# A change to a kernel

A Trainium2 kernel in raw Bass. Each change is traced through the code before it is run; then its result is given, and at the end why.

## The inputs

The reference program's inputs, by name, type and shape:

~~~text
x: float32 [4, 256, 256]
fside_BxSxS_0: float32 [4, 256, 256]
cond_512: float32 [4, 64]
L0_cond_w: float32 [256]
L0_cond_u: float32 [256]
L0_attn_Wq: float32 [2048, 256]
L0_attn_bq: float32 [2048]
L0_attn_Wk: float32 [512, 256]
L0_attn_bk: float32 [512]
L0_attn_Wv: float32 [512, 256]
L0_attn_bv: float32 [512]
L0_attn_Wo: float32 [256, 2048]
L0_attn_bo: float32 [256]
L0_attn_key_weights: float32 [32]
L0_cond2_w: float32 [256]
L0_cond2_u: float32 [256]
L0_ffn_gate_w: float32 [8, 256]
L0_ffn_w_gate: float32 [8, 256, 176]
L0_ffn_w_up: float32 [8, 256, 176]
L0_ffn_w_down: float32 [8, 176, 256]
L0_ffn_shgate_w: float32 [256]
L0_ffn_shw_gate: float32 [256, 352]
L0_ffn_shw_up: float32 [256, 352]
L0_ffn_shw_down: float32 [352, 256]
L1_cond_w: float32 [256]
L1_cond_u: float32 [256]
L1_attn_w1: float32 [320, 256]
L1_attn_b1: float32 [320]
L1_attn_conv_w: float32 [320, 320, 4]
L1_attn_conv_b: float32 [320]
L1_attn_wa: float32 [320, 320]
L1_attn_ba: float32 [320]
L1_attn_wx: float32 [320, 320]
L1_attn_bx: float32 [320]
L1_attn_lam: float32 [320]
L1_attn_w2: float32 [256, 320]
L1_attn_b2: float32 [256]
L1_cond2_w: float32 [256]
L1_cond2_u: float32 [256]
L1_ffn_wg: float32 [256, 8]
L1_ffn_fc1_w: float32 [8, 256, 1024]
L1_ffn_fc1_b: float32 [8, 1024]
L1_ffn_fc2_w: float32 [8, 1024, 256]
L1_ffn_fc2_b: float32 [8, 256]
L2_cond_w: float32 [256]
L2_cond_u: float32 [256]
L2_attn_Wq: float32 [256, 2048]
L2_attn_Wk: float32 [256, 2048]
L2_attn_Wv: float32 [256, 2048]
L2_attn_Wo: float32 [2048, 256]
L2_attn_bo: float32 [256]
L2_cond2_w: float32 [256]
L2_cond2_u: float32 [256]
L2_ffn_weight: float32 [256, 256]
L2_ffn_scale_weight: float32 [256]
L2_ffn_bias: float32 [256]
L3_cond_w: float32 [256]
L3_cond_u: float32 [256]
L3_attn_time_decay: float32 [256]
L3_attn_time_first: float32 [256]
L3_attn_time_mix_k: float32 [1, 1, 256]
L3_attn_time_mix_v: float32 [1, 1, 256]
L3_attn_time_mix_r: float32 [1, 1, 256]
L3_attn_Wk: float32 [256, 256]
L3_attn_Wv: float32 [256, 256]
L3_attn_Wr: float32 [256, 256]
L3_attn_Wo: float32 [256, 256]
L3_cond2_w: float32 [256]
L3_cond2_u: float32 [256]
L3_ffn_gate_w: float32 [8, 256]
L3_ffn_w_gate: float32 [8, 256, 176]
L3_ffn_w_up: float32 [8, 256, 176]
L3_ffn_w_down: float32 [8, 176, 256]
L3_ffn_sw_gate: float32 [256, 704]
L3_ffn_sw_up: float32 [256, 704]
L3_ffn_sw_down: float32 [704, 256]
L3_ffn_shared_gate_w: float32 [256, 1]
~~~

## The kernel

This version passes the check below. Parts that the changes do not touch are left out, as marked.

~~~python
from contextlib import ExitStack
import numpy as np
import concourse.bass as bass
from concourse import mybir
P = 128
NB, T, C = 4, 256, 256
NT = NB * T
CH = C // P
HALF = NT // 2
NL = 8
NP = CH * NB
HALF_FIRST = (0, 1, 4, 5, 2, 3, 6, 7)
# ... lines 13 to 15 left out
NE, EH = 8, 176
L0_SH, L3_SH = 352, 704
R1, TAPS = 320, 4
FF, CAP = 1024, 256
# ... lines 20 to 40 left out
class Steps:
    def __init__(self, eng, sem):
        self.eng, self.sem, self.base, self.n = eng, sem, 0, 0
    def mark(self, ins):
        self.n += 1
        return ins.then_inc(self.sem, 1)
    def wait(self):
        self.eng.wait_ge(self.sem, self.base + self.n)
    def link(self, ins):
        self.mark(ins)
        self.wait()
# ... lines 52 to 57 left out
def build_program(nc, io):
    outer = ExitStack()
    def sem(name):
        return outer.enter_context(nc.semaphore(name))
    def keep(name, shape, dt=F32):
        return outer.enter_context(nc.sbuf_tensor(name, shape, dt))
    xT = keep("xT", [P, CH, NT])
    xin = keep("xin", [P, CH, NT])
# ... lines 66 to 70 left out
    gain = keep("gain", [P, NB])
    mod = keep("mod", [P, 3, CH, NT])
# ... lines 73 to 77 left out
    terms = keep("terms", [P, 2, 2, T])
    sums = keep("sums", [P, 2, 2, T])
# ... lines 80 to 82 left out
    uk_ready = sem("uk_ready")
    euk_ready = sem("euk_ready")
# ... lines 85 to 96 left out
    dstep, astep, pstep = steps["dve"], steps["act"], steps["pool"]
# ... lines 98 to 102 left out
    def part(x, i):
        return x[:, :, :].rearrange("p c t -> p (c t)")[:, ds(i * T, T)]
    def turn_of(l, i):
        if l < 2:
            return NP * l + HALF_FIRST.index(i)
        group = next(g for g in TOGETHER if l in g)
        return NP * group[0] + len(group) * i + l - group[0]
    def piece_scan(dve, l, i, k, step):
        if step == 0:
            dve.tensor_scalar(uk[:, k, :], part(fside, i), vec("u", NP * l + i), 30.0, ALU.add, ALU.min).then_inc(uk_ready, 1)
            return
        dec = decay[:, ds(NP * l + i, 1)]
        kind, src = ((0, ekv), (1, ek))[(step - 1) // 2]
        if step % 2:
            dve.tensor_tensor_scan(scans[:, k, kind, 0, :], dec.to_broadcast([P, T]), part(src, i), 0.0, ALU.mult, ALU.add)
            return
        ins = dve.tensor_tensor_scan(scans[:, k, kind, 1, 0:T - 1][:, ::-1], part(src, i)[:, 1:T][:, ::-1],
# ... lines 120 to 123 left out
        for step in range(5):
            piece_scan(dve, l, i, k, step)
    def piece_act(act, l, i, k):
        act.wait_ge(uk_ready, turn_of(l, i) + 1)
        act.activation(terms[:, k, 1, :], uk[:, k, :], ACT.Exp).then_inc(euk_ready, 1)
    def piece_sum(pool, l, i, k, step):
        if step == 0:
            pool.wait_ge(euk_ready, turn_of(l, i) + 1)
            pool.wait_ge(scans_ready, turn_of(l, i) + 1)
            pstep.mark(pool.tensor_tensor(sums[:, k, :, :], scans[:, k, :, 0, :], scans[:, k, :, 1, :], ALU.add))
        elif step == 1:
            pstep.mark(pool.tensor_tensor(terms[:, k, 0, :], terms[:, k, 1, :], part(fside, i), ALU.mult))
        else:
            pstep.wait()
            pool.tensor_tensor(sums[:, k, :, :], sums[:, k, :, :], terms[:, k, :, :], ALU.add).then_inc(sums_ready, 1)
    def piece_pool(pool, l, i, k):
        for step in range(3):
            piece_sum(pool, l, i, k, step)
    PIECE_POOL_STEPS = 2
    def piece_quotient(dve, l, i, k, step):
# ... lines 144 to 161 stand in the diff
        pool.tensor_tensor(terms[:, k, 0, :], terms[:, k, 1, :], part(fside, i), ALU.mult).then_inc(bonus_ready, 1)
    def first_total(pe, p, total):
        k = p % 2
        pe.wait_ge(scans_ready, p + 1)
        pe.matmul(total, ident[:, :], scans[:, k, :, 0, :], start=True, stop=False)
        pe.matmul(total, ident[:, :], scans[:, k, :, 1, :], start=False, stop=False)
        pe.wait_ge(bonus_ready, p + 1)
        pe.matmul(total, ident[:, :], terms[:, k, :, :], start=False, stop=True).then_inc(sums_ready, 1)
    def first_scans(dve, p):
        for step in range(1, 5):
            piece_scan(dve, 0, HALF_FIRST[p], p % 2, step)
    def first_quotient(dve, p, total):
        i, k = HALF_FIRST[p], p % 2
        den = sums[:, k, 1, :]
        dve.wait_ge(sums_ready, p + 1)
        dstep.mark(dve.tensor_scalar(den, total[:, T:2 * T], 1e-8, None, ALU.max))
        if p + 2 < NP:
            piece_scan(dve, 0, HALF_FIRST[p + 2], k, 0)
        dstep.wait()
        dstep.link(dve.reciprocal(den, den))
        dstep.mark(dve.tensor_tensor(part(mod[:, 0], i), total[:, 0:T], den, ALU.mult))
    def block_dve(dve, l):
        for i in range(NP):
# ... lines 185 to 187 left out
        piece_finish(dve, l, NP - 1, (NP - 1) % 2)
    def block_act(act, l):
        for i in range(NP):
            piece_act(act, l, i, i % 2)
    def block_pool(pool, l):
        for i in range(NP):
# ... lines 194 to 203 left out
    def condition_half(dve, l, sig, h):
        dve.wait_ge(sig_ready, 2 * l + h + 1)
        for b in (2 * h, 2 * h + 1):
            c = slice(b * T, (b + 1) * T)
            ins = dve.scalar_tensor_tensor(out=xin[:, :, c], in0=sig[:, :, c], scalar=gain[:, b:b + 1],
                                           in1=mod[:, l % 3, :, c], op0=ALU.mult, op1=ALU.mult)
        ins.then_inc(xin_ready, 1)
    def quarter(x, n):
        return x[:, n % 2, n // 2 * HALF:(n // 2 + 1) * HALF]
    def quarter_act(act, l, n):
        act.activation(quarter(xin, n), quarter(xT, n), ACT.Sigmoid).then_inc(sig_ready, 1)
    def added_act(act, l, n):
        act.wait_ge(x_added, ADDED[l - 1] + n + 1)
        quarter_act(act, l, n)
    def quarter_dve(dve, l, n):
# ... lines 219 to 225 stand in the diff
    chosen_dram = nc.dram_tensor("chosen_out_scratch", (2 * NT, C), F32, kind="Internal").ap()
    chosen_zeroed = sem("chosen_zeroed")
    l0_weights = ExitStack()
    wkvq = l0_weights.enter_context(nc.sbuf_tensor("wkvq", [P, 512 + 1024], F32))
    ps_s = l0_weights.enter_context(nc.psum_tensor("ps_s", [P, 2, 1024], F32))
    totals = [ps_s[:, k, 0:HALF] for k in range(2)]
    w_early, w_late = sem("w_kv_q0_q1"), sem("w_q2_q3")
    EARLY = 1024
    FIRST_PIECES = 5
    def stage_first():
        with ExitStack() as st:
# ... lines 237 to 274 left out
            def _(act):
# ... lines 276 to 278 left out
                astep.link(act.activation(wexp[:, 0, :], vecs[:, 0:2 * NL], ACT.Exp))
                act.activation(wexp[:, 1, :], wexp[:, 0, :], ACT.Exp, scale=-1.0).then_inc(s_wexp, 1)
                def bound_exp(h):
                    act.wait_ge(s_fmin, h + 1)
                    act.activation(parts(ek)[h], parts(fmin)[h], ACT.Exp).then_inc(s_ek, 1)
                bound_exp(0)
                bound_exp(1)
                for p in range(FIRST_PIECES):
                    if p == 2:
                        bound_exp(2)
                    if p == FIRST_PIECES - 1:
                        act.wait_ge(s_x, 16)
                        condition_act(act, xin)
                    piece_act(act, 0, HALF_FIRST[p], p % 2)
            @block.vector
            def _(dve):
# ... lines 295 to 333 left out
                dstep.wait()
                condition_half(dve, 0, xin, 0)
    stage_first()
    def stage_l0_attn(l):
# ... lines 338 to 341 left out
        with ExitStack() as st:
            def sb(name, shape, dt=F32):
                return st.enter_context(nc.sbuf_tensor(name, shape, dt))
# ... lines 345 to 409 left out
            def next_piece(p):
                return l + 1, HALF_FIRST[p], p % 2
# ... lines 412 to 513 left out
            def _(act):
                def evac(n, what):
# ... lines 516 to 590 left out
            def _(dve):
                def rope_first(h, what, step):
# ... lines 593 to 606 left out
                    else:
                        dstep.wait()
                        out = kr[:, 0, 2 * h:2 * h + 2, :].rearrange("p b t -> p (b t)") if k else qr[:, 0, columns]
                        dve.tensor_tensor(out, a, b, ALU.add).then_inc(s["rope_done"], 1)
                def rope_sin(n, what):
# ... lines 612 to 618 left out
                    dstep.mark(dve.tensor_tensor(heads(t2[:, :], NB), heads(swapped, NB), sinb, ALU.mult))
                def rope_add(n, what):
                    dstep.wait()
# ... lines 622 to 632 left out
                def max_rows(g):
                    dve.wait_ge(s["s_ready"], g + 1)
                    for i in range(4):
                        view, m = scores(g)[i // 2][:, i % 2, :], mask[:, 0:T] if i < 2 else mask[:, P:T]
                        ins = dve.tensor_tensor_reduce(out=view, in0=view, in1=m, scale=-1.0, scalar=-NEG, op0=ALU.add,
# ... lines 638 to 652 left out
                for p in range(FIRST_PIECES, NP):
# ... lines 654 to 658 left out
                first_quotient(dve, NP - 1, totals[(NP - 1) % 2])
                dstep.wait()
# ... lines 661 to 665 left out
                for c in range(L0_PAIRS):
                    for u in range(NU):
# ... lines 668 to 689 left out
                            rope_add(c + 1, 0)
                        if c < LAST and u == 13:
                            rope_sin(c + 1, "k")
                        if c < LAST and u == 14:
                            rope_add(c + 1, "k")
                        if u in (0, 3) and c:
                            for step in (0, 1, 2) if u == 0 else (3, 4):
# ... lines 697 to 705 stand in the diff
                        if u == 15:
                            piece_finish(dve, *next_piece(2 * c))
                        if c == LAST and u in (12, 13):
                            for step in (0, 1, 2) if u == 12 else (3, 4):
                                piece_scan(dve, *next_piece(NP - 1), step)
                recip(ALL - 1)
                piece_finish(dve, *next_piece(NP - 1))
# ... lines 713 to 717 left out
            def _(pe):
                def item(n, what):
# ... lines 720 to 732 left out
                    if what[0] == "v":
                        for t in range(NB):
                            for k in range(CH):
                                ins = pe.matmul(ps[:, t * P:(t + 1) * P],
                                                xin[:, k, h * HALF + t * P:h * HALF + t * P + P], wv[:, k, :],
                                                start=(k == 0), stop=(k == CH - 1))
                    else:
                        w = wk if what[0] == "k" else wq[:, int(what[1])]
                        for k in range(CH):
                            ins = pe.matmul(ps[:, :], w[:, k, :], xin[:, k, h * HALF:(h + 1) * HALF],
# ... lines 743 to 751 left out
                def score(g):
# ... lines 753 to 756 left out
                    elif b == 0:
# ... lines 758 to 851 left out
    def route_act(act, lt, n):
        act.wait_ge(sub_ready, n)
        act.activation(lt[:, 1, :, :], lt[:, 1, :, :], ACT.Exp).then_inc(exp_ready, 1)
    def route_dve(dve, lt, one, rank, n):
        bc = lambda v: v.unsqueeze(2).to_broadcast([P, 8, NE])
        dstep.link(dve.tensor_reduce(one[:, 2, :], lt[:, 0, :, :], AX_X, ALU.max))
        dve.tensor_tensor(lt[:, 1, :, :], lt[:, 0, :, :], bc(one[:, 2, :]), ALU.subtract).then_inc(sub_ready, 1)
# ... lines 859 to 876 left out
    def stage_moe(l, name):
        NE_CH = EH * NE // P
        NCH = NE_CH + -(-(L0_SH if name == "L0" else L3_SH) // P)
        more = l + 1 < NL
        with ExitStack() as st:
            def sb(n, shape, dt=F32):
                return st.enter_context(nc.sbuf_tensor(name + n, shape, dt))
# ... lines 884 to 895 left out
            rowsb = sig
            act_g = sb("actg", [P, 2, HALF])
            hid = sb("hid", [P, NCH, NT])
            ps_y = st.enter_context(nc.psum_tensor(name + "ps_y", [P, CH, 2, HALF], F32))
# ... lines 900 to 903 left out
            def after(eng, n, count):
                if count > 0:
                    eng.wait_ge(s[n], moe_left[n] + count)
# ... lines 907 to 909 left out
            def _(sp):
# ... lines 911 to 925 left out
                else:
                    for n in range(4):
                        sp.wait_ge(x_added, ADDED[l] + n + 1)
                        sp.dma_start(quarter(io["yT"], n), quarter(xT, n)).then_inc(stored, 16)
                    sp.wait_ge(stored, 64)
            @block.gpsimd
            def _(pool):
                def weigh(ch, which):
                    after(pool, "prod_ready", 2 * ch + 2)
                    pool.tensor_tensor(hid[:, ch, :], hid[:, ch, :], rowsb[:, which, :], ALU.mult).then_inc(s["hid_ready"], 1)
                for ch in range(NCH):
                    if more and ch % 2 == 0:
                        piece_pool(pool, l + 1, ch // 2, ch // 2 % 2)
                    if not more:
                        if ch == 0:
                            after(pool, "rows_ready", 1)
                        weigh(ch, 0 if ch < NE_CH else 1)
                if more:
                    piece_pool(pool, l + 1, NP - 1, (NP - 1) % 2)
            @block.scalar
            def _(act):
                def gu_split(ch):
                    after(act, f"gu{ch % 2}", 16 * (ch // 2) + 16)
                    after(act, "gu_done", 2 * ch - 2)
                    act.activation(wgu_hi[:, ch % 2, :], wgu[:, ch % 2, :], ACT.Identity).then_inc(s["gu_hi"], 1)
                def dn_split(ch):
                    k = ch % 2
                    after(act, f"dn{k}", 16 * (ch // 2) + 16)
                    after(act, "hid_ready", ch + 1)
                    after(act, "down_done", ch - 1)
                    if ch == 1:
                        after(act, "gu_done", 2 * NCH)
                    act.activation(wdn_hi[:, k, :], wdn[:, k, :], ACT.Identity)
                    for h in range(2):
                        half = slice(h * HALF, (h + 1) * HALF)
                        act.activation(hid_hi[:, k, half], hid[:, ch, half], ACT.Identity).then_inc(s["dn_hi"], 1)
                quarter_act(act, l, 3)
                for h in range(2):
                    act.wait_ge(xin_ready, 2 * l + 1 + h)
                    act.activation(half_of(xin_hi, h), half_of(xin, h), ACT.Identity).then_inc(s["x_hi"], 1)
                gu_split(0)
                route_act(act, lt, l // 6 * 2 + 1)
                after(act, "router_done", 1)
                logits = ps_y[:, 0, 0, 0:8 * (NE + 1)].rearrange("p (t e) -> p t e", t=8)
                act.activation(wide[:, 1, :, :], logits[:, :, NE:NE + 1].to_broadcast([P, 8, P]),
                               ACT.Sigmoid).then_inc(s["shared_ready"], 1)
                for ch in range(NCH):
                    for h in range(2):
                        if h == 0 and ch + 1 < NCH:
                            gu_split(ch + 1)
                        after(act, "gu_done", 2 * ch + h + 1)
                        after(act, "prod_ready", 2 * ch + h - 1)
                        act.activation(act_g[:, h, :], ps_g[:, h, :], ACT.Silu).then_inc(s["silu_done"], 1)
                        if more and ch % 2 == 0 and h == 0:
                            piece_act(act, l + 1, ch // 2, ch // 2 % 2)
                        if (ch, h) == (1, 1):
                            after(act, "rows_done", 1)
                            for j in range(2):
                                ins = act.activation(rowsb[:, j, :], ps_y[:, j, :, :].rearrange("p a t -> p (a t)"),
                                                     ACT.Identity)
                            ins.then_inc(s["rows_ready"], 1)
                for ch in range(1, NCH):
                    dn_split(ch)
                    if more and ch == 2:
                        piece_act(act, l + 1, NP - 1, (NP - 1) % 2)
                if more:
# ... lines 992 to 995 left out
            def _(dve):
                def gu_split(ch):
                    k = ch % 2
                    after(dve, "gu_hi", ch + 1)
                    dve.tensor_tensor(wgu_lo[:, k, :], wgu[:, k, :], wgu_hi[:, k, :], ALU.subtract).then_inc(s["gu_lo"], 1)
                def dn_split(ch):
                    k = ch % 2
                    for h in range(2):
                        half = slice(h * HALF, (h + 1) * HALF)
                        after(dve, "dn_hi", 2 * ch + h - 1)
                        if h == 0:
                            dve.tensor_tensor(wdn_lo[:, k, :], wdn[:, k, :], wdn_hi[:, k, :], ALU.subtract)
                        dve.tensor_tensor(hid_lo[:, k, half], hid[:, ch, half], hid_hi[:, k, half],
                                          ALU.subtract).then_inc(s["dn_lo"], 1)
# ... lines 1010 to 1017 stand in the diff
                            piece_scan(dve, l + 1, i, i % 2, step)
                def quotient_steps(i, steps):
                    if more and i >= 0:
                        for step in steps:
                            piece_quotient(dve, l + 1, i, i % 2, step)
                quarter_dve(dve, l, 2)
                quarter_dve(dve, l, 3)
                for h in range(2):
                    after(dve, "x_hi", h + 1)
                    dve.tensor_tensor(half_of(xin_lo, h), half_of(xin, h), half_of(xin_hi, h),
                                      ALU.subtract).then_inc(s["x_lo"], 1)
                gu_split(0)
                after(dve, "router_done", 1)
                after(dve, "ld_gate", 32)
                logits = ps_y[:, 0, 0, 0:8 * (NE + 1)].rearrange("p (t e) -> p t e", t=8)
# ... lines 1033 to 1045 left out
                for ch in range(NCH):
                    i = ch // 2
                    for h in range(2):
                        if h == 0 and ch + 1 < NCH:
                            gu_split(ch + 1)
                        after(dve, "silu_done", 2 * ch + h + 1)
                        dve.tensor_tensor(hid[:, ch, h * HALF:(h + 1) * HALF], act_g[:, h, :], ps_u[:, h, :],
                                          ALU.mult).then_inc(s["prod_ready"], 1)
                        if more and h == 1 and ch >= 2:
                            weigh(ch - 2)
                        if i < NP - 1:
                            if ch % 2 == 0:
                                scan_steps(i, ((1, 2), (3, 4))[h])
                            elif h == 0 and i < NP - 2:
# ... lines 1060 to 1086 stand in the diff
                    dve.tensor_tensor(x, x, ps_y[:, n % 2, n // 2, :], ALU.add).then_inc(x_added, 1)
                    if more and n >= 2:
                        quarter_dve(dve, l + 1, n - 2)
            @block.tensor
            def _(pe):
                unread_products(pe, ps_y[:, 1, 1, :], 4)
                after(pe, "ld_gate", 32)
                pe.wait_ge(xin_ready, 2 * l + 2)
                for t in range(8):
                    for k in range(CH):
                        ins = pe.matmul(ps_y[:, 0, 0, t * (NE + 1):(t + 1) * (NE + 1)], xin[:, k, t * P:(t + 1) * P],
                                        wgate[:, k, :], start=(k == 0), stop=(k == CH - 1))
                ins.then_inc(s["router_done"], 1)
                def gate_up(ch):
                    k = ch % 2
                    after(pe, "gu_lo", ch + 1)
                    for h in range(2):
                        after(pe, "prod_ready", 2 * ch + h - 1)
                        if ch == 0:
                            after(pe, "x_lo", h + 1)
# ... lines 1107 to 1112 left out
                def rows():
                    after(pe, "comb_ready", 1)
                    after(pe, "shared_ready", 1)
                    for j in range(2):
                        for t in range(8):
                            ins = pe.transpose(ps_y[:, j, t // 4, t % 4 * P:t % 4 * P + P], wide[:, j, t, :], ident[:, :])
                    ins.then_inc(s["rows_done"], 1)
                def down(ch):
                    k = ch % 2
                    if ch == 0:
                        after(pe, "rows_ready", 1)
# ... lines 1124 to 1130 stand in the diff
                        for m in range(CH):
                            for j, (w, x) in enumerate(terms):
                                ins = pe.matmul(ps_y[:, m, h, :], w[:, k, m * P:(m + 1) * P], x[:, h * HALF:(h + 1) * HALF],
                                                start=(ch == 0), stop=(ch == NCH - 1 and j == 2))
                            if ch == NCH - 1:
                                ins.then_inc(s["down_done"], 1)
                    if ch < NCH - 1:
                        ins.then_inc(s["down_done"], 1)
                for ch in range(NCH):
                    gate_up(ch)
                    if ch == 1:
                        rows()
                for ch in range(NCH):
                    if ch == 1:
                        after(pe, "silu_done", 2 * NCH)
                        unread_products(pe, ps_g[:, 0, :], 2)
                    down(ch)
                if more:
                    unread_products(pe, ps_g[:, 0, :], 2)
            left = {n: 1 for n in ("router_done", "shared_ready", "comb_ready", "rows_done", "rows_ready")}
            left.update(ld_gate=32, gu_done=2 * NCH, silu_done=2 * NCH, prod_ready=2 * NCH, hid_ready=NCH, down_done=NCH + 3)
            left.update(x_hi=2, x_lo=2, gu_hi=NCH, gu_lo=NCH, dn_hi=2 * NCH - 2, dn_lo=2 * NCH - 2)
            for k in range(2):
                left[f"gu{k}"] = left[f"dn{k}"] = 16 * len(range(k, NCH, 2))
            for n in moe_left:
                moe_left[n] += left[n]
    def stage_l1_attn(l):
        TP = T + 6
        RC = 3
        rows = (P, P, R1 - 2 * P)
        with ExitStack() as st:
            def sb(n, shape, dt=F32):
                return st.enter_context(nc.sbuf_tensor("R_" + n, shape, dt))
# ... lines 1164 to 1166 left out
            hid = sb("hid", [P, CH, NB, TP])
# ... lines 1168 to 1175 left out
            names = ("ld_conv ld_gate ld_w2 zeroed done evac lam_ln "
# ... lines 1177 to 1191 left out
            def _(pool):
                pstep.mark(pool.memset(zeros[:, :], 0.0))
                pool.memset(hid[:, :, :, :], 0.0)
# ... lines 1195 to 1199 left out
            def _(act):
                quarter_act(act, l, 3)
                astep.link(act.activation(lam[:, 0, :], vecs[:, VEC["lam"][0]:VEC["lam"][0] + RC], ACT.Abs))
                astep.link(act.activation(lam[:, 1, :], lam[:, 0, :], ACT.Exp, scale=-1.0))
                act.activation(lam[:, 2, :], lam[:, 1, :], ACT.Ln, bias=1.0).then_inc(s["lam_ln"], 1)
                act.wait_ge(s["zeroed"], 1)
                pair = lambda x: x.rearrange("p (b t) -> p b t", b=2)
                def first(h):
                    for f in range(RC):
                        g = 3 * h + f
                        act.wait_ge(s["done"], g + 1)
                        if f < 2:
                            ins = act.activation(hid[:, f, 2 * h:2 * h + 2, 3:3 + T], pair(ps[:, g, :]), ACT.Silu, bias=vec("b1", f))
                        else:
                            act.activation(hid2[0:64, 2 * h:2 * h + 2, 3:3 + T], pair(ps[0:64, g, :]), ACT.Silu,
# ... lines 1215 to 1217 left out
                        ins.then_inc(s["evac"], 1)
                def convolved(h, f):
                    g, n = G_CONV[h] + f, rows[f]
                    act.wait_ge(s["done"], g + 1)
                    act.activation(conv[0:n, f, h512(h)], ps[0:n, g % 8, :], ACT.Identity,
                                   bias=vec("convb", f)[0:n, :]).then_inc(s["evac"], 1)
                def gates(h, j):
                    dst, b = ((rec, "ba"), (inp, "bx"))[j]
                    for f in range(RC):
                        g, n = G_GATE[h] + RC * j + f, rows[f]
                        act.wait_ge(s["done"], g + 1)
                        act.activation(dst[0:n, f, h512(h)], ps[0:n, g % 8, :], ACT.Sigmoid,
                                       bias=vec(b, f)[0:n, :]).then_inc(s["evac"], 1)
                def powers(h):
                    act.wait_ge(s["lam_ready"], 1)
                    act.wait_ge(s["evac"], G_GATE[h] + RC)
# ... lines 1234 to 1247 left out
                def next_piece(i):
                    piece_act(act, l + 1, i, i % 2)
# ... lines 1250 to 1274 left out
            def _(dve):
# ... lines 1276 to 1284 left out
                for h in range(2):
# ... lines 1286 to 1290 left out
                    dve.wait_ge(s["evac"], G_GATE[h] + 2 * RC)
# ... lines 1292 to 1313 left out
            def _(pe):
                group = [0]
                def product(pairs, n):
                    g = group[0]
                    group[0] += 1
                    if g >= 8:
                        pe.wait_ge(s["evac"], g - 7)
# ... lines 1321 to 1329 left out
                for h in range(2):
                    pe.wait_ge(s["evac"], 3 * (h + 1))
# ... lines 1332 to 1338 left out
                    pe.wait_ge(s["evac"], G_CONV[h] + RC)
# ... lines 1340 to 1344 left out
                for h in range(2):
                    for m in range(CH):
                        if m == 0:
                            pe.wait_ge(s["evac"], G_OUT + 2 * h + m - 7)
# ... lines 1349 to 1356 left out
                pe.wait_ge(s["evac"], G_OUT - 3)
                unread_products(pe, ps[:, (G_OUT + 4) % 8, :], 2)
    def stage_l1_ffn(l):
        HC = FF // P
        with ExitStack() as st:
            def sb(n, shape, dt=F32):
                return st.enter_context(nc.sbuf_tensor("E_" + n, shape, dt))
# ... lines 1364 to 1372 left out
            before = sb("before", [P, NE * 16])
# ... lines 1374 to 1384 left out
            rows = sb("rows", [P, 16, C])
            dT = sb("dT", [P, CH, SLOTS])
            hid = sb("hid", [P, 2, HC, CAP])
# ... lines 1388 to 1398 left out
            def _(sp):
# ... lines 1400 to 1416 left out
                for q in range(4):
                    for choice_k in range(2):
                        first = choice_k * NT + 2 * q * P
# ... lines 1420 to 1423 left out
            def _(pool):
                pool.wait_ge(s["tok_stored"], 16)
                pool.wait_ge(s["token_ready"], 1)
                for i in range(16):
                    pool.indirect_dma_start(out=rows[:, i, :], out_offset=None, in_=tok_dram,
                                            in_offset=bass.IndirectOffsetOnAxis(ap=tokeni[:, i:i + 1], axis=0),
                                            bounds_check=NT - 1, oob_is_err=False) \
                        .then_inc(s["rows0a" if i < 2 else f"rows{i // 4}"], 16)
# ... lines 1432 to 1446 left out
            def _(act):
# ... lines 1448 to 1455 left out
                def turned(n, first, last):
                    act.wait_ge(s["rows_turned"], n + 1)
                    bank = first % HALF
                    act.activation(dT[:, 0, first:last], ps[:, 6, bank:bank + last - first], ACT.Identity).then_inc(s["dT_act"], 1)
# ... lines 1460 to 1487 left out
            def _(dve):
# ... lines 1489 to 1495 left out
                dve.tensor_tensor_scan(before[:, :], seq[:, 2, :], hot[:, :], 0.0, ALU.mult, ALU.add).then_inc(s["before_ready"], 1)
# ... lines 1497 to 1534 left out
                def turned(n, first, last):
                    dve.wait_ge(s["rows_turned"], n + 1)
                    bank = first % HALF
                    dve.tensor_copy(dT[:, 1, first:last], ps[:, 7, bank:bank + last - first]).then_inc(s["dT_dve"], 1)
# ... lines 1539 to 1577 left out
            def _(pe):
# ... lines 1579 to 1643 left out
                for e in range(NE):
# ... lines 1645 to 1648 left out
                    if e % 2 and e // 2 + 1 < 4:
                        g = e // 2 + 1
                        pe.wait_ge(s[f"rows{g}"], 64)
# ... lines 1652 to 1664 left out
    def stage_l2_attn(l):
# ... lines 1666 to 1668 left out
        with ExitStack() as st:
            def sb(n, shape, dt=F32):
                return st.enter_context(nc.sbuf_tensor("K_" + n, shape, dt))
# ... lines 1672 to 1687 left out
            ps_y = st.enter_context(nc.psum_tensor("K_ps_y", [P, HALF], F32))
# ... lines 1689 to 1714 left out
            def _(pool):
                pstep.mark(pool.memset(kv[:, :, :, :], 0.0))
                pool.memset(vs[:, :, :, :, HD:HS], 1.0).then_inc(s["zeroed"], 1)
                def split(p, k, n):
                    pool.wait_ge(s["w_hi"], p + 1)
                    pool.tensor_tensor(wqkv_lo[:, k, :, :], wqkv[:, k, :, :], wqkv_hi[:, k, :, :],
                                       ALU.subtract).then_inc(s["w_lo"], 1)
                def split_wo(p, k):
                    pool.wait_ge(s["wo_hi"], p + 1)
                    pool.tensor_tensor(wo_lo[:, k, :], wo[:, k, :], wo_hi[:, k, :], ALU.subtract).then_inc(s["wo_lo"], 1)
# ... lines 1725 to 1734 left out
            def _(act):
# ... lines 1736 to 1745 left out
                for h in range(2):
                    act.wait_ge(xin_ready, 2 * l + 1 + h)
                    act.activation(half_of(xin_hi, h), half_of(xin, h), ACT.Identity).then_inc(s["x_hi"], 1)
# ... lines 1749 to 1758 left out
                def step(n, j, i):
# ... lines 1760 to 1763 left out
                    act.activation(qT[:, j % 2, :], ps_q[:, :], ACT.Relu).then_inc(s["q_evac"], 1)
# ... lines 1765 to 1794 left out
            def _(dve):
                def turned(n, k):
                    dve.wait_ge(s["t_evac"], n + 1)
                    dve.tensor_tensor(oT_lo[:, k, :], ps_t[:, :], oT_hi[:, k, :], ALU.subtract).then_inc(s["t_low"], 1)
# ... lines 1799 to 1802 left out
                for h in range(2):
                    dve.wait_ge(s["x_hi"], h + 1)
                    dve.tensor_tensor(half_of(xin_lo, h), half_of(xin, h), half_of(xin_hi, h),
                                      ALU.subtract).then_inc(s["x_lo"], 1)
# ... lines 1807 to 1945 left out
    def stage_l2_ffn(l):
        with ExitStack() as st:
# ... lines 1948 to 1953 left out
            def _(pool):
                piece_pool(pool, l + 2, NP - 1, 1)
            @block.scalar
            def _(act):
                quarter_act(act, l, 3)
                for g in range(4):
                    act.wait_ge(s["done"], g + 1)
                    act.activation(scaled[:, g, :], ps[:, g, :], ACT.Identity, scale=vec("fscale", g % 2),
# ... lines 1962 to 1967 left out
            def _(dve):
                quarter_dve(dve, l, 2)
                quarter_dve(dve, l, 3)
                piece_finish(dve, l + 1, NP - 1, 0)
                for g in range(4):
                    dve.wait_ge(s["scaled"], g + 1)
                    x = quarter(xT, g)
                    dve.tensor_tensor(x, x, scaled[:, g, :], ALU.add).then_inc(x_added, 1)
                    if g == 0:
                        piece_finish(dve, l + 2, NP - 1, 1)
# ... lines 1978 to 1980 left out
            def _(pe):
                pe.wait_ge(ld_fw, 16)
                for g in range(4):
# ... lines 1984 to 1986 left out
                    for k in range(CH):
                        ins = pe.matmul(ps[:, g, :], fw[:, k, m * P:(m + 1) * P], xin[:, k, half(g // 2)],
# ... lines 1989 to 1991 left out
    def stage_l3_attn(l):
        LOW = -1.0e38
        with ExitStack() as st:
            def sb(n, shape, dt=F32):
                return st.enter_context(nc.sbuf_tensor("V_" + n, shape, dt))
# ... lines 1997 to 2001 left out
            top = sb("top", [P, CH, NB, T + 1])
            num = sb("num", [P, CH, NB, T + 1])
            den = sb("den", [P, CH, NB, T + 1])
            grow = sb("grow", [P, CH, NT])
            ps = st.enter_context(nc.psum_tensor("V_ps", [P, 8, HALF], F32))
            keep1, keep2 = sb("keep1", [P, CH, NT]), sb("keep2", [P, CH, NT])
            out1, out2 = sb("out1", [P, CH, NT]), sig
            names = "ld_w w_exp scaled mixed done evac diff_ready exp_ready num_ready top_ready rwkv_ready".split()
            s = {n: sem("V_" + n) for n in names}
            block = st.enter_context(nc.Block())
            half = lambda h: slice(h * HALF, (h + 1) * HALF)
            wave = lambda x: x.rearrange("p (b t) -> p b t", b=NB)
            @block.sync
            def _(sp):
# ... lines 2016 to 2022 stand in the diff
                    b = slice(first, first + n)
# ... lines 2024 to 2029 stand in the diff
            def _(act):
                quarter_act(act, l, 3)
                act.wait_ge(xin_ready, 2 * l + 2)
                for j, n in enumerate(("mk", "mv", "mr")):
                    for ch in range(CH):
                        act.activation(mixed[:, j, ch, :], xin[:, ch, :], ACT.Identity, scale=vec(n, ch)).then_inc(s["scaled"], 1)
                act.activation(rest[:, 6:8], vecs[:, VEC["decay"][0]:VEC["decay"][0] + 2], ACT.Exp).then_inc(s["w_exp"], 1)
                def evac(g):
                    dst, ch, h = (k, v, r)[g // 4], g // 2 % 2, g % 2
                    act.wait_ge(s["done"], g + 1)
                    act.activation(dst[:, ch, half(h)], ps[:, g % 8, :], ACT.Sigmoid if g >= 8 else ACT.Identity) \
                        .then_inc(s["evac"], 1)
                for g in range(8):
                    evac(g)
# ... lines 2044 to 2051 stand in the diff
                for n in range(3):
                    added_act(act, l + 1, n)
            @block.vector
            def _(dve):
                quarter_dve(dve, l, 2)
                quarter_dve(dve, l, 3)
                dve.memset(top[:, :, :, 0:1], LOW)
                dve.memset(num[:, :, :, 0:1], 0.0)
                dve.memset(den[:, :, :, 0:1], 0.0)
                dstep.link(dve.tensor_scalar(rest[:, 0:6], vecs[:, VEC["mk"][0]:VEC["mk"][0] + 6], -1.0, 1.0, ALU.mult, ALU.add))
                for j in range(3):
                    for ch in range(CH):
                        dve.wait_ge(s["scaled"], 2 * j + ch + 1)
                        m = wave(mixed[:, j, ch, :])[:, :, 1:T]
                        ins = dve.scalar_tensor_tensor(out=m, in0=wave(xin[:, ch, :])[:, :, 0:T - 1],
                                                       scalar=rest[:, 2 * j + ch:2 * j + ch + 1], in1=m, op0=ALU.mult, op1=ALU.add)
                    ins.then_inc(s["mixed"], 1)
                dve.wait_ge(s["w_exp"], 1)
                dstep.link(dve.tensor_scalar(rest[:, 6:8], rest[:, 6:8], -1.0, None, ALU.mult))
                for ch in range(CH):
                    dve.wait_ge(s["evac"], 2 * ch + 2)
                    decayed, first, kc = rest[:, 6 + ch:7 + ch], vec("first", ch), wave(k[:, ch, :])
                    for b in range(NB):
# ... lines 2075 to 2088 stand in the diff
                    dstep.link(dve.tensor_tensor(grow[:, ch, :], keep2[:, ch, :], v[:, ch, :], ALU.mult))
                    for b in range(NB):
                        c = slice(b * T, (b + 1) * T)
                        dve.tensor_tensor_scan(num[:, ch, b, 1:T + 1], keep1[:, ch, c], grow[:, ch, c], 0.0, ALU.mult, ALU.add)
                    for b in range(NB):
                        c = slice(b * T, (b + 1) * T)
                        ins = dve.tensor_tensor_scan(den[:, ch, b, 1:T + 1], keep1[:, ch, c], keep2[:, ch, c], 0.0,
                                                     ALU.mult, ALU.add)
                    dstep.mark(ins)
                    dve.wait_ge(s["exp_ready"], 2 * ch + 2)
                    dstep.link(dve.tensor_tensor(k[:, ch, :], out2[:, ch, :], v[:, ch, :], ALU.mult))
                    d, e1, e2 = den[:, ch, :, 0:T], wave(out1[:, ch, :]), wave(out2[:, ch, :])
# ... lines 2101 to 2103 left out
                    for part_of in ((slice(0, NT),) if ch == 0 else (half(0), half(1))):
                        dstep.link(dve.reciprocal(out2[:, ch, part_of], out2[:, ch, part_of]))
                        dve.wait_ge(s["top_ready"], ch + 1 + (part_of.start > 0))
                        dve.tensor_tensor(r[:, ch, part_of], r[:, ch, part_of], out2[:, ch, part_of],
                                          ALU.mult).then_inc(s["rwkv_ready"], 1)
                for g in range(4):
                    dve.wait_ge(s["done"], 12 + g + 1)
                    x = quarter(xT, g)
# ... lines 2112 to 2115 left out
            def _(pe):
                unread_products(pe, ps[:, 7, :], 7)
                pe.wait_ge(s["ld_w"], 16)
                for g in range(16):
# ... lines 2120 to 2122 left out
                    else:
                        m, h = h, m
                        if g == 12:
                            pe.wait_ge(s["evac"], 8)
# ... lines 2127 to 2131 left out
                    if g >= 8:
                        pe.wait_ge(s["evac"], g - 7)
# ... lines 2134 to 2243 left out
~~~

## The check

Each version is built for the chip and then run in the instruction-level simulator with its race detector on. The run must end, and the outputs must be finite and agree with the reference within bounds. A version can fail by a data race, a semaphore race, a deadlock, NaN or inf, wrong values, a read of memory that it has not written, or a refusal by the build. The simulator fills memory that was never written with NaN and refuses most reads of bytes that still belong to an earlier tile.

## Change 1, to the kernel above

~~~diff
--- before.py
+++ after.py
@@ -144,18 +144,14 @@
         den = sums[:, k, 1, :]
         if step == 0:
             dve.wait_ge(sums_ready, turn_of(l, i) + 1)
-            dstep.mark(dve.tensor_scalar(den, den, 1e-8, None, ALU.max))
-        elif step == 1:
-            dstep.wait()
             dstep.mark(dve.reciprocal(den, den))
         else:
             dstep.wait()
-            dstep.mark(dve.scalar_tensor_tensor(out=part(mod[:, l % 3], i), in0=sums[:, k, 0, :], scalar=gain[:, i % NB:i % NB + 1],
-                                                in1=den, op0=ALU.mult, op1=ALU.mult))
+            dstep.mark(dve.scalar_tensor_tensor(out=part(mod[:, l % 3], i), in0=den, scalar=1e8, in1=sums[:, k, 0, :],
+                                                op0=ALU.min, op1=ALU.mult))
     def piece_finish(dve, l, i, k):
-        for step in range(3):
+        for step in range(2):
             piece_quotient(dve, l, i, k, step)
-    PIECE_DVE_STEPS = 3
     def first_bonus(pool, p):
         i, k = HALF_FIRST[p], p % 2
         pool.wait_ge(euk_ready, p + 1)
@@ -219,7 +215,10 @@
         if n == 0:
             dstep.wait()
         dve.wait_ge(sig_ready, 4 * l - 1 + n)
-        ins = dve.tensor_tensor(quarter(xin, n), quarter(xin, n), quarter(mod[:, l % 3], n), ALU.mult)
+        for b in (n // 2 * 2, n // 2 * 2 + 1):
+            x = xin[:, n % 2, b * T:(b + 1) * T]
+            ins = dve.scalar_tensor_tensor(out=x, in0=x, scalar=gain[:, b:b + 1], in1=mod[:, l % 3, n % 2, b * T:(b + 1) * T],
+                                           op0=ALU.mult, op1=ALU.mult)
         if n % 2:
             ins.then_inc(xin_ready, 1)
     tok_dram = nc.dram_tensor("token_scratch", (NT, C), F32, kind="Internal").ap()
@@ -697,9 +696,8 @@
                                 piece_scan(dve, *next_piece(2 * c - 1), step)
                         if u == 7 and c:
                             piece_quotient(dve, *next_piece(2 * c - 1), 0)
+                        if u == 8 and c:
                             piece_quotient(dve, *next_piece(2 * c - 1), 1)
-                        if u == 8 and c:
-                            piece_quotient(dve, *next_piece(2 * c - 1), 2)
                         if u in (4, 8, 10, 11):
                             for step in {4: (0,), 8: (1, 2), 10: (3,), 11: (4,)}[u]:
                                 piece_scan(dve, *next_piece(2 * c), step)
@@ -1010,8 +1008,12 @@
                 def weigh(ch):
                     after(dve, "rows_ready", 1)
                     after(dve, "prod_ready", 2 * ch + 2)
-                    dve.tensor_tensor(hid[:, ch, :], hid[:, ch, :], rowsb[:, 0 if ch < NE_CH else 1, :],
-                                      ALU.mult).then_inc(s["hid_ready"], 1)
+                    which = 0 if ch < NE_CH else 1
+                    if ch < NCH - 2:
+                        rows = ps_y[:, which, :, :].rearrange("p a t -> p (a t)")
+                    else:
+                        rows = rowsb[:, which, :]
+                    dve.tensor_tensor(hid[:, ch, :], hid[:, ch, :], rows, ALU.mult).then_inc(s["hid_ready"], 1)
                 def scan_steps(i, steps):
                     if more:
                         for step in steps:
@@ -1060,27 +1062,27 @@
                                 quotient_steps(i - 1, (0,))
                                 scan_steps(i + 1, (0,))
                             elif h == 1 and i < NP - 2:
-                                quotient_steps(i - 1, (1, 2))
+                                quotient_steps(i - 1, (1,))
                 if more:
                     weigh(NCH - 2)
                     weigh(NCH - 1)
                 for ch in range(1, NCH):
                     dn_split(ch)
                     if ch == 2:
-                        quotient_steps(NP - 3, (0, 1, 2))
+                        quotient_steps(NP - 3, (0, 1))
                         scan_steps(NP - 1, (0,))
                     if ch == 3:
                         scan_steps(NP - 1, (1, 2))
                     if ch == 4:
                         scan_steps(NP - 1, (3, 4))
                     if ch == 5:
-                        quotient_steps(NP - 2, (0, 1))
+                        quotient_steps(NP - 2, (0,))
                     if ch == 6:
-                        quotient_steps(NP - 2, (2,))
+                        quotient_steps(NP - 2, (1,))
                     if ch == 8:
-                        quotient_steps(NP - 1, (0, 1))
+                        quotient_steps(NP - 1, (0,))
                     if ch == 9:
-                        quotient_steps(NP - 1, (2,))
+                        quotient_steps(NP - 1, (1,))
                 for n in range(4):
                     after(dve, "down_done", NCH + n)
                     x = quarter(xT, n)
@@ -1124,7 +1126,7 @@
                     terms = ((wdn_hi, hid_hi[:, k, :]), (wdn_hi, hid_lo[:, k, :]), (wdn_lo, hid_hi[:, k, :]))
                     if ch == 0:
                         after(pe, "dn0", 16)
-                        after(pe, "hid_ready", 1)
+                        after(pe, "hid_ready", NCH - 2 if more else 1)
                         terms = ((wdn, hid[:, 0, :]),)
                     for h in range(2):
                         after(pe, "dn_lo", 2 * ch + h - 1 if ch else 0)
@@ -2016,7 +2018,6 @@
                 sp.dma_start(w[:, :, :, :], io["l3_w"]).then_inc(s["ld_w"], 16)
             @block.gpsimd
             def _(pool):
-                pool.wait_ge(s["evac"], 12)
                 for ch, first, n in ((0, 0, NB), (1, 0, NB // 2), (1, NB // 2, NB // 2)):
                     if first == 0:
                         pool.wait_ge(s["num_ready"], ch + 1)
@@ -2024,6 +2025,8 @@
                     x = num[:, ch, b, 0:T]
                     pstep.link(pool.tensor_tensor(x, x, wave(out1[:, ch, :])[:, b, :], ALU.mult))
                     pstep.link(pool.tensor_tensor(x, x, wave(k[:, ch, :])[:, b, :], ALU.add))
+                    if ch == 0:
+                        pool.wait_ge(s["evac"], 12)
                     rb = wave(r[:, ch, :])[:, b, :]
                     pool.tensor_tensor(rb, rb, x, ALU.mult).then_inc(s["top_ready"], 1)
             @block.scalar
@@ -2044,8 +2047,11 @@
                 for ch in range(CH):
                     for j, pair in enumerate(((keep1, keep2), (out1, out2))):
                         act.wait_ge(s["diff_ready"], 2 * ch + j + 1)
+                        diff, other = pair if j == 0 else pair[::-1]
+                        act.activation(other[:, ch, :], diff[:, ch, :], ACT.Relu)
+                        astep.link(act.activation(diff[:, ch, :], diff[:, ch, :], ACT.Relu, scale=-1.0))
                         for x in pair:
-                            ins = act.activation(x[:, ch, :], x[:, ch, :], ACT.Exp)
+                            ins = act.activation(x[:, ch, :], x[:, ch, :], ACT.Exp, scale=-1.0)
                         ins.then_inc(s["exp_ready"], 1)
                 for g in range(8, 12):
                     evac(g)
@@ -2075,14 +2081,10 @@
                         ins = dve.tensor_tensor_scan(top[:, ch, b, 1:T + 1], decayed.to_broadcast([P, T]),
                                                      k[:, ch, b * T:(b + 1) * T], LOW, ALU.add, ALU.max)
                     dstep.link(ins)
-                    before, after = top[:, ch, :, 0:T], top[:, ch, :, 1:T + 1]
-                    dve.scalar_tensor_tensor(out=wave(keep1[:, ch, :]), in0=before, scalar=decayed, in1=after,
-                                             op0=ALU.add, op1=ALU.subtract)
-                    dve.tensor_tensor(wave(keep2[:, ch, :]), kc, after, ALU.subtract).then_inc(s["diff_ready"], 1)
-                    dstep.link(dve.scalar_tensor_tensor(out=wave(out2[:, ch, :]), in0=kc, scalar=first, in1=before,
-                                                        op0=ALU.add, op1=ALU.max))
-                    dstep.link(dve.tensor_tensor(wave(out1[:, ch, :]), before, wave(out2[:, ch, :]), ALU.subtract))
-                    dve.scalar_tensor_tensor(out=wave(out2[:, ch, :]), in0=kc, scalar=first, in1=wave(out2[:, ch, :]),
+                    before = top[:, ch, :, 0:T]
+                    dve.scalar_tensor_tensor(out=wave(keep1[:, ch, :]), in0=before, scalar=decayed, in1=kc,
+                                             op0=ALU.add, op1=ALU.subtract).then_inc(s["diff_ready"], 1)
+                    dve.scalar_tensor_tensor(out=wave(out2[:, ch, :]), in0=kc, scalar=first, in1=before,
                                              op0=ALU.add, op1=ALU.subtract).then_inc(s["diff_ready"], 1)
                 for ch in range(CH):
                     dve.wait_ge(s["exp_ready"], 2 * ch + 1)
~~~

### Trace

1. Hunks in the diff's order.
 - `piece_quotient`, `piece_finish`: two steps, `reciprocal` then `scalar_tensor_tensor` with `min` and `mult`; touches `sums[:, k]` and `mod[:, l % 3]`. `gain` and the constant `PIECE_DVE_STEPS` go.
 - `quarter_dve`: two instructions per quarter over `xin`, `gain`, `mod`; `xin_ready` rides on the last.
 - L0 attention: two quotient steps, at u 7 and 8.
 - MoE `weigh`: reads `ps_y` instead of `rowsb` for ch below NCH-2.
 - MoE schedule: the step lists shrink.
 - `down(0)`: `hid_ready` threshold becomes NCH-2 when `more`.
 - L3 Pool: the wait for `evac` 12 moves down.
 - L3 ScalarE: two Relu passes before each Exp pair, `scale=-1.0`.
 - L3 VectorE: five instructions become two, writing `keep1` and `out2`.

2. Is the clamp unchanged? Before: 1/max(den, 1e-8). Now: min(1/den, 1e8), then times the numerator. For positive den these agree. Den sums scan terms and `terms[:, k, 1]`, an Exp of a value capped at 30, so it is positive unless everything underflows. An exact zero would give an infinite reciprocal inside `den`, which is clamped to 1e8 in the next instruction. The inputs are not shown, so a small doubt about an intermediate inf remains.

3. Order inside the quotient. Step 0 waits for `sums_ready` at `turn_of + 1` and marks the reciprocal; step 1 does `dstep.wait()` before reading den. The Trainium skill's Vector engine page says a same-engine read-after-write needs a semaphore, and it has one. `sums[:, k, 0, :]` is SBUF from Pool, covered by `sums_ready`. The operands are two SBUF tensors and an immediate, which are legal.

4. Can Pool refill `sums[:, k]` too early? MoE, i=1 (ch 2 and 3): at ch=3, h=0 comes quotient(0) step 0, then `uk` for piece 2; at h=1 quotient(0) step 1; at ch=4 the scans of piece 2. Pool waits for `scans_ready` of piece 2, raised after quotient(0). Middle, i=5: quotient(4), then piece 6. Tail: quotient 5 (both steps) at ch 2, scans of 7 at ch 3 and 4, quotient 6 at ch 5 and 6, quotient 7 at ch 8 and 9. Every piece still gets steps 0 and 1 exactly once. In L0 attention, `u == 7` runs step 0 and `u == 8` step 1, before that slot's scan steps.

5. Is gain applied exactly once? For l=0, `first_quotient` stores no gain and `condition_half` multiplies by it. For l of 1 or more, `piece_quotient` used it with index `i % NB`; now `quarter_dve` does. Quarter n=0: b = 0, 1, columns 0 to 511, channel 0. n=3: b = 2, 3, columns 512 to 1023, channel 1. `part` places i at channel i // 4, batch i % 4, so the index agrees. n=2 likewise gives b = 2, 3. Both instructions write disjoint columns; the increment on the second for odd n follows the first in VectorE's FIFO. `sig_ready` is awaited before both. `gain` was already read by VectorE in stage first.

6. `PIECE_DVE_STEPS` is removed; no printed line uses it. Unprinted callers cannot be read; the verdict does not rest on them.

7. MoE `weigh`. Which banks? `ps_y[:, which, :, :]` covers two 2 KiB banks, 1024 fp32, matching `hid[:, ch, :]`. Only one input is PSUM, so the skill's PSUM page rule of one PSUM tensor input holds. Contents: `rows()` transposes `wide[:, j, t, :]` into `ps_y[:, j, t // 4, ...]`, the very bytes ScalarE copies to `rowsb`. Values are identical.

8. Who else touches those banks? ScalarE copies j=0, 1 and raises `rows_ready` on the second; `weigh` waits for it, so the two readers do not overlap. The logits reads precede `shared_ready` and `comb_ready`, which `rows()` waits for. The next writer is `down(0)`. NCH for L0 is 11 + 3 = 14. `weigh(0)` runs at ch=2, `weigh(5)` at ch=7, `weigh(11)` at ch=13: twelve PSUM readers, indices 0 to 11, exactly `ch < NCH - 2`. `after(pe, "hid_ready", NCH - 2 if more else 1)` asks 12, so the first start=True matmul follows the last read. `weigh(12)` and `weigh(13)` use `rowsb`. In the last layer Pool weighs from `rowsb`, with no PSUM read, and threshold 1 is enough.

9. Could threshold 12 deadlock? PE issues all `gate_up` calls before `down(0)`. VectorE reaches `weigh(11)` after `silu_done` 28, which needs `gu_done` 28, already issued by PE. ScalarE's `dn_split(1)` waits `hid_ready` 2 and `gu_done` 28, and needs `down_done` 0. ScalarE `down_done` from chunk 0 is needed only at `dn_split(2)`. No cycle.

10. L3 algebra. With d = before + decayed - k: old `keep1` = min(d, 0) = -relu(-d), old `keep2` = min(-d, 0) = -relu(d). ScalarE at j=0: diff=`keep1`, other=`keep2`; other = relu(d), diff = relu(-d), then Exp with scale -1. Both match. At j=1 `pair[::-1]` gives diff=`out2`, other=`out1`; e = k + first - before; old `out2` = -relu(-e), old `out1` = -relu(e). Both match. At t=0, before is -1.0e38: relu gives 1e38 or 0 and Exp gives 0 or 1, all finite.

11. L3 order. `diff_ready` goes 1, 2 for ch 0 and 3, 4 for ch 1, matching `2 * ch + j + 1`. VectorE's `dstep.link(ins)` covers `top` first. ScalarE: the first Relu reads diff; the second rewrites diff in place. Is that write-after-read safe? ScalarE is a strict FIFO per the skill; the second streams each element after the first's reads were issued. The measured hazard named there is read-after-write. The skill does not state write-after-read for ScalarE in so many words, so some doubt stays about the detector. The Exp pair reads both results after `astep.link` on the second Relu; FIFO puts the first Relu behind that same wait. The `exp_ready` increment stays one per pair.

12. VectorE writes `out2` while ScalarE works on `keep1` and `keep2`: disjoint. `out1` is first written by ScalarE's Relu, then read after `exp_ready` 2 and 4. The removed names `after` and `keep2` writes have no printed reader without ScalarE's write before it.

13. Pool in L3. The first product reads `num`, `out1`, then `k`. Previously `evac` 12 also ordered `out1`. Now `num_ready` must: VectorE waited `exp_ready` at `2 * ch + 2` and linked the new `k` before the omitted lines 2101 to 2103, where the increment must sit, since it is on no printed VectorE instruction. `r` is first touched after `pool.wait_ge(s["evac"], 12)` in the ch=0 trip; the ch=1 trips follow on Pool's queue with the semaphore already at 12. Could it deadlock? ScalarE's evac 8 to 11 wait only on PE groups, whose `evac` g-7 thresholds of 1 to 4 are met early.

14. Weighing: no certain fault was found. The riskiest new access is VectorE's PSUM read in `weigh` against `down(0)`, closed by the `hid_ready` threshold NCH-2. Next come the in-place Relu on ScalarE and a zero denominator. The forecast is a pass.

Verdict before the run: it passes the check (chance of passing: 84 in 100).

### Result

The version passed the check. It also gave the right result on a Trainium2 chip.

## Why change 1 passed

A near version failed with a data race:

~~~text
RaceCondition: Single-core race (core 0)
WRITE(terms) without proper synchronization with prior op READ(terms) which is Pool instruction #186, but this WRITE is only synchronized with Pool instructions through #184.
Prior Instruction I-3832 :  PL TensorTensor out=[dt.float32@terms_set:[[1024, 128], [1, 256]]] in=[dt.float32@terms_set+256:[[1024, 128], [1, 256]], dt.float32@fside_set:[[2048, 128], [1, 256]]] op=AluOpType.mult  update:S[pool_steps]++1
Current Instruction I-3937 : ACT Activation wait:S[uk_ready]>=19 out=[dt.float32@terms_set+256:[[1024, 128], [1, 256]]] in=[dt.float32@uk_set:[[512, 128], [1, 256]], 0, 1, 0] func=ActivationFunctionType.Exp  update:S[euk_ready]++1
~~~

From that version to this one:

~~~diff
--- before.py
+++ after.py
@@ -1060,7 +1060,8 @@
                                 scan_steps(i, ((1, 2), (3, 4))[h])
                             elif h == 0 and i < NP - 2:
+                                quotient_steps(i - 1, (0,))
                                 scan_steps(i + 1, (0,))
                             elif h == 1 and i < NP - 2:
-                                quotient_steps(i - 1, (0, 1))
+                                quotient_steps(i - 1, (1,))
                 if more:
                     weigh(NCH - 2)
~~~

The easiest break is in the MoE stage's double-buffered `terms`. ScalarE's Exp in `piece_act` overwrites `terms[:, k, 1, :]` after waiting only on `uk_ready`. It has no direct wait on Pool, which still reads the slot for the piece two earlier.

The order comes through VectorE. At odd ch, h == 0, `quotient_steps(i - 1, (0,))` waits for `sums_ready`, then `scan_steps(i + 1, (0,))` raises `uk_ready`. Pool raises `sums_ready` on its last add, after `pstep.wait()` has covered the product, so both Pool reads are done.

The near version moved that step 0 to h == 1, behind `scan_steps(i + 1, (0,))`. Its message names the pair: the Exp with `S[uk_ready]>=19` writes `terms_set+256` (k = 0) while Pool instruction #186, the `mult` of `terms[:, k, 1, :]`, is unordered; cover ends at #184. Threshold 19 is turn 18, likely layer 2, piece 2 against piece 0, since `TOGETHER` is not printed.

This version merges away one quotient step but leaves step 0 first and shortens only `(1, 2)` to `(1,)`. The rule, that an overwrite needs an ordering path from every earlier reader on another engine, comes from the message; the path comes from the code.

The trace in hindsight. Step 4 comes nearest: it recounts "at ch=3, h=0 comes quotient(0) step 0, then `uk` for piece 2", the exact order that protects `terms`. But it asks only about Pool refilling `sums` and closes on `scans_ready`; the Exp overwriting `terms` is never raised. Step 14 ranks the PSUM read in `weigh` highest. That is a real risk, and the count of 12 against readers 0 to 11 is right.

Steps 6 and 13 rest on left-out lines (unseen callers, the place of `num_ready`), as does the `comb_ready` order in step 8. The pass settles the checker's view of the in-place Relu in step 11 and the zero denominator in step 2 for the tested inputs. The chip run gave right results too, though it proves no ordering in general.

To carry over. When the steps of a software pipeline are merged or moved, follow each double-buffered slot to every engine that overwrites it. Check that the wait on the old readers still stands before the increment that releases the new writer, even when that wait sits on a third engine.
